# A change to a kernel

A Trainium2 kernel in raw Bass. Each change is traced through the code before it is run; then its result is given, and at the end why.

## The reference

~~~python
import numpy as np
import jax
import jax.numpy as jnp
def _softmax(x, axis=-1):
    return jax.nn.softmax(x, axis=axis)
def _gelu(x):
    return jax.nn.gelu(x, approximate=True)
def _silu(x):
    return jax.nn.silu(x)
def _sigmoid(x):
    return jax.nn.sigmoid(x)
def _layernorm(x, axis=-1, eps=1e-05):
    m = jnp.mean(x, axis=axis, keepdims=True)
    v = jnp.var(x, axis=axis, keepdims=True)
    return (x - m) / jnp.sqrt(v + eps)
def _scatter_add(tgt, idx, src, axis=0):
    return tgt.at[idx].add(src)
def _segment_sum(src, seg, n):
    return jax.ops.segment_sum(src, seg, n)
kernel_name = 'mk_gnn_resnorm_d2_gnn_r64_12c019'
def setup_inputs(seed: int=0):
    np.random.seed(seed)
    _w = jnp.asarray
    def _rec_inputs():
        import jax
        import jax.numpy as jnp
        _gk = jax.random.key(seed)
        x = 7.22e-05 + 1 * jax.random.normal(jax.random.fold_in(_gk, 1), (100000, 64), jnp.float32)
        src = jax.random.randint(jax.random.fold_in(_gk, 2), (50000,), 0, 100000, jnp.int32)
        dst = jnp.minimum((100000 * jax.random.uniform(jax.random.fold_in(_gk, 3), (50000,)) ** 2.0).astype(jnp.int32), 99999)
        _o = jnp.argsort(dst, stable=True)
        src = src[_o]
        dst = dst[_o]
        return (x, src, dst)
    x, src, dst = _rec_inputs()
    def _L0_gnn_setup():
        import jax, jax.numpy as jnp
        import numpy as np
        N = 2048
        IN_DIM = 64
        OUT_DIM = 64
        K = 6
        E = N * K
        key = jax.random.key(seed)
        k1, k2, k3, k4 = jax.random.split(key, 4)
        x = jax.random.normal(k1, (N, IN_DIM), dtype=jnp.float32)
        W = jax.random.normal(k2, (2 * IN_DIM, OUT_DIM), dtype=jnp.float32) / np.sqrt(2 * IN_DIM)
        b = jax.random.normal(k3, (OUT_DIM,), dtype=jnp.float32) * 0.01
        tgt = jnp.repeat(jnp.arange(N, dtype=jnp.int32), K)
        src = jax.random.randint(k4, (E,), 0, N, dtype=jnp.int32)
        edge_index = jnp.stack([tgt, src], axis=0)
        return {'x': x, 'W': W, 'b': b, 'edge_index': edge_index}
    _L0_gnn_all = _L0_gnn_setup()
    _L0_gnn_in = {k: v for k, v in _L0_gnn_all.items() if k in ('W', 'b')}
    del _L0_gnn_all
    def _L1_gnn_setup():
        import jax, jax.numpy as jnp
        import numpy as np
        N_NODES = 100000
        N_EDGES = 25000
        N_CHANNELS = 64
        HIDDEN_DIM = 32
        POLY_DEGREE = 5
        DEG_CLAMP = 1000000.0
        key = jax.random.key(seed)
        k1, k2, k3, k4, k5, k6 = jax.random.split(key, 6)
        x = jax.random.normal(k1, (N_NODES, N_CHANNELS), dtype=jnp.float32)
        edge_index = jax.random.randint(k2, (2, N_EDGES), 0, N_NODES, dtype=jnp.int32)
        fan1 = N_CHANNELS + 4
        W1 = jax.random.uniform(k3, (HIDDEN_DIM, fan1), jnp.float32, -1.0, 1.0) / np.sqrt(fan1)
        b1 = jax.random.uniform(k4, (HIDDEN_DIM,), jnp.float32, -1.0, 1.0) / np.sqrt(fan1)
        W2 = jax.random.uniform(k5, (POLY_DEGREE + 1, HIDDEN_DIM), jnp.float32, -1.0, 1.0) / np.sqrt(HIDDEN_DIM)
        b2 = jax.random.uniform(k6, (POLY_DEGREE + 1,), jnp.float32, -1.0, 1.0) / np.sqrt(HIDDEN_DIM)
        return {'x': x, 'edge_index': edge_index, 'W1': W1, 'b1': b1, 'W2': W2, 'b2': b2}
    _L1_gnn_all = _L1_gnn_setup()
    _L1_gnn_in = {k: v for k, v in _L1_gnn_all.items() if k in ('W1', 'b1', 'W2', 'b2')}
    del _L1_gnn_all
    return {'x': x, 'src': src, 'dst': dst, 'L0_gnn_W': _L0_gnn_in['W'], 'L0_gnn_b': _L0_gnn_in['b'], 'L1_gnn_W1': _L1_gnn_in['W1'], 'L1_gnn_b1': _L1_gnn_in['b1'], 'L1_gnn_W2': _L1_gnn_in['W2'], 'L1_gnn_b2': _L1_gnn_in['b2']}
def reference(x, src, dst, L0_gnn_W, L0_gnn_b, L1_gnn_W1, L1_gnn_b1, L1_gnn_W2, L1_gnn_b2):
    import jax
    import jax.numpy as jnp
    def _L0_gnn_ref(x, W, b, edge_index):
        import jax, jax.numpy as jnp
        import numpy as np
        N = 2048
        IN_DIM = 64
        OUT_DIM = 64
        K = 6
        E = N * K
        tgt = edge_index[0]
        src = edge_index[1]
        x_i = x[tgt]
        x_j = x[src]
        edge_feat = jnp.concatenate([x_i, x_j - x_i], axis=1)
        h = jax.nn.relu(edge_feat @ W + b)
        out = jax.ops.segment_max(h, tgt, num_segments=x.shape[0], indices_are_sorted=True)
        return jnp.maximum(out, 0.0)
    def _L1_gnn_ref(x, edge_index, W1, b1, W2, b2):
        import jax, jax.numpy as jnp
        import numpy as np
        N_NODES = 100000
        N_EDGES = 25000
        N_CHANNELS = 64
        HIDDEN_DIM = 32
        POLY_DEGREE = 5
        DEG_CLAMP = 1000000.0
        N, C = x.shape
        E = edge_index.shape[1]
        row, col = (edge_index[0], edge_index[1])
        deg = jax.ops.segment_sum(jnp.ones((E,), x.dtype), col, num_segments=N)
        deg_inv_sqrt = jnp.minimum(deg ** (-0.5), DEG_CLAMP)
        deg_inv_sqrt = jnp.where(jnp.isinf(deg_inv_sqrt), 0.0, deg_inv_sqrt)
        norm = deg_inv_sqrt[row] * deg_inv_sqrt[col]
        x_mean = x.mean(axis=0)
        stats = jnp.stack([x.mean(), x.std(ddof=1), jnp.asarray(N, x.dtype), jnp.asarray(E, x.dtype)])
        coeff_in = jnp.concatenate([x_mean, stats])
        h = jax.nn.relu(W1 @ coeff_in + b1)
        coeffs = jax.nn.softmax(W2 @ h + b2)
        result = coeffs[0] * x
        tx = x
        for k in range(1, POLY_DEGREE + 1):
            tx = jax.ops.segment_sum(norm[:, None] * tx[col], row, num_segments=N)
            result = result + coeffs[k] * tx
        return result
    edge_index = jnp.stack([src, dst])
    x = _layernorm(x + _L0_gnn_ref(x, L0_gnn_W, L0_gnn_b, edge_index), axis=-1)
    x = _layernorm(x + _L1_gnn_ref(x, edge_index, L1_gnn_W1, L1_gnn_b1, L1_gnn_W2, L1_gnn_b2), axis=-1)
    return x
_drawn_inputs = setup_inputs
def setup_inputs(seed=0):
    import zlib
    import numpy as np
    out = dict(_drawn_inputs(seed))
    spreads = {}
    factors = {'L0_gnn_b': 8.0}
    for name, (base, spread) in spreads.items():
        noise = np.random.default_rng([zlib.crc32(name.encode()), seed]).standard_normal(out[name].shape)
        drawn = base * np.exp(spread * noise) if base else spread * noise
        out[name] = jnp.asarray(drawn.astype(out[name].dtype))
    for name, factor in factors.items():
        out[name] = (out[name] * factor).astype(out[name].dtype)
    return out
~~~

## The kernel

This version passes the check below. Parts that the changes do not touch are left out, as marked.

~~~python
from contextlib import ExitStack, contextmanager
import concourse.bass as bass
from concourse import mybir
FP32, FP16, BF16 = mybir.dt.float32, mybir.dt.float16, mybir.dt.bfloat16
I32, U32, U8 = mybir.dt.int32, mybir.dt.uint32, mybir.dt.uint8
ALU = mybir.AluOpType
ACT = mybir.ActivationFunctionType
AX = mybir.AxisListType
ds = bass.ds
P = 128
N = 100000
C = 64
# ... lines 13 to 19 left out
NP = 125
NC = N // NP
NR = NC // 2
NROW = 2 * NP
BANK = 512
ET = 392
EB = ET // 4
QB = 50
GT = 4
GPOS = GT * P
NG = 100
NT = NG * GT
NPOS = NG * GPOS
assert E + 2 * GPOS <= NPOS
BLK = 4
# ... lines 35 to 40 stand in the diff
ROUNDS = 49
TAIL_W = (NPOS + P - ROUNDS * 1024) * 2 * C // P
SPLIT = (0, 112, NP)
def bc(ap, n):
    return ap.unsqueeze(2).to_broadcast([ap.shape[0], ap.shape[1], n])
@contextmanager
def semaphores(nc):
    held = []
    def sem(name):
        held.append(nc.alloc_semaphore(name))
        return held[-1]
    yield sem
# ... lines 53 to 56 left out
class Chain:
    def __init__(self, eng, sem):
        self.eng, self.sem, self.n = eng, sem, 0
    def __call__(self, instruction):
        instruction.then_inc(self.sem, 1)
        self.n += 1
        self.eng.wait_ge(self.sem, self.n)
def settle(eng, k, *values):
    for v in values:
        eng.lower_val(v)
    eng.wait_ge(k.begun, 1)
    return values
def node_dma(eng, sem, dst, src):
    for a, b in zip(SPLIT, SPLIT[1:]):
        eng.dma_start(dst(a, b), src(a, b)).then_inc(sem, 16)
def build(nc, x, src, dst, W0, b0, W1, b1, W2, b2, out):
    def dram(name, shape, dt):
        return nc.dram_tensor(name, shape, dt).ap()
    d = Names()
    d.x, d.src, d.dst, d.out = x, src, dst, out
    d.W0, d.b0, d.W1, d.b1, d.W2, d.b2 = W0, b0, W1, b1, W2, b2
    d.src_rows = dram("src_rows", [ET * P], FP32)
    d.hi_rows = dram("hi_rows", [ET * P], FP32)
    d.dst_hi_rows = dram("dst_hi_rows", [ET * P], FP32)
    d.rec = dram("rec", [REC, EXT], FP32)
    d.x_ext = dram("x_ext", [N + 1, EXT], FP32)
    d.nd = dram("nd", [N + 1, 4], FP32)
    d.x1 = dram("x1", [NPOS + P, C], FP32)
    d.tab = [dram(f"tab{t}", [NPOS + P, 2 * C], FP32) for t in range(2)]
    with ExitStack() as keep:
        def sb(name, shape, dt=FP32):
            return keep.enter_context(nc.sbuf_tensor(name, shape, dt))
        k = Names()
        k.ident, k.upper, k.ones = sb("ident", [P, P]), sb("upper", [P, P]), sb("ones", [P, P])
        k.iota = sb("iota", [P, NR], FP16)
        k.D, k.last, k.idle = sb("D", [NP, NC]), sb("last", [NP, NC]), sb("idle", [NP, NC])
        k.coef, k.eps, k.rounds = sb("coef", [P, 8]), sb("eps", [P, 1]), sb("rounds", [1, 5], I32)
        k.Wd, k.Wb = sb("Wd", [P, P]), sb("Wb", [EXT + 1, 2 * C])
        k.begun = nc.alloc_semaphore("begun")
        count_and_place(nc, d, k)
        with nc.sbuf_tensor("cont", [C, NPOS], U8) as cont, ExitStack() as scope:
            def sb(name, shape, dt=FP32):
                return scope.enter_context(nc.sbuf_tensor(name, shape, dt))
# ... lines 100 to 102 left out
            k.mean2, k.M2n = sb("mean2", [NP, NC]), sb("M2n", [NP, NC])
            with nc.psum_tensor("sums", [KN, BANK], FP32) as k.sums_ps:
# ... lines 105 to 111 left out
def count_and_place(nc, d, k):
    with ExitStack() as scope:
        def sb(name, shape, dt=FP32):
            return scope.enter_context(nc.sbuf_tensor(name, shape, dt))
        sem = scope.enter_context(semaphores(nc))
# ... lines 117 to 122 left out
        edge_x = sb("edge_x", [P, EB, 4, C])
        nd_pad = sb("nd_pad", [1, 4])
        wa, wb = sb("wa", [P, C]), sb("wb", [P, C])
        inn = sb("inn", [NP, NC])
        both = sb("both", [NP, NC])
        start = sb("start", [NP, 2, NC])
        front = scope.enter_context(ExitStack())
        def sb(name, shape, dt=FP32):
            return front.enter_context(nc.sbuf_tensor(name, shape, dt))
        cnt = sb("cnt", [NP, 3, NC])
        x_at = sb("x_at", [P, ET + 8], U32)
        lo8, power = sb("lo8", [P, BLK * P]), sb("power", [P, BLK * P])
        bit_weight = sb("bit_weight", [NP, 8])
# ... lines 136 to 142 stand in the diff
        vch, pch = sem("vch"), sem("pch")
        weights_in, blank_Wb = sem("weights_in"), sem("blank_Wb")
        with (nc.sbuf_tensor("ids", [P, 2, BLK, P], I32) as ids,
              nc.sbuf_tensor("id_rows", [P, 2, BLK, P], FP32) as rows,
              nc.sbuf_tensor("hirow", [P, 2, BLK, P], FP32) as hirow,
              nc.sbuf_tensor("bit", [P, BLK * P], FP32) as bit, nc.sbuf_tensor("high", [P, BLK * P], FP32) as high,
              nc.psum_tensor("tr_ps", [P, 4, BANK], FP32) as tr_ps, nc.Block() as block):
            @block.gpsimd
            def _(pool):
# ... lines 152 to 154 left out
                pool.memset(zeros[:], 0.0).then_inc(init, 1)
# ... lines 156 to 178 left out
            def _(act):
# ... lines 180 to 184 left out
                act.dma_start(k.Wb[EXT:EXT + 1, C:2 * C], d.b0.unsqueeze(0)).then_inc(weights_in, 16)
                act.wait_ge(const_ready, 1)
                act.dma_start(k.Wb[EXT - 1:EXT, 0:C], k.ones[0:1, 0:C]).then_inc(weights_in, 16)
                act.wait_ge(weights_in, 7 * 16)
            @block.vector
            def _(dve):
# ... lines 191 to 193 left out
                dve.memset(rec0[:, :, C:EXT], float(N)).then_inc(init, 1)
# ... lines 195 to 230 left out
            def _(sp):
                sp.wait_ge(ids_blank, 1)
                full = E // P
                for which, v in enumerate((d.src, d.dst)):
# ... lines 235 to 240 left out
                    sp.dma_start(ids[full - t:full - t + 1, which, BLK - 1, 0:E - full * P],
                                 v[full * P:E].unsqueeze(0)).then_inc(ids_ready, 16)
# ... lines 243 to 249 left out
        oh_ready, oh_used, far_done, dst_ready = (
            [sem(f"{nm}{s}") for s in range(2)] for nm in ("oh_ready", "oh_used", "far_done", "dst_ready"))
        zero_ready, counted, cch, fch, ych = sem("zero_ready"), sem("counted"), sem("cch"), sem("fch"), sem("ych")
        pref_in, pref_out = sem("pref_in"), sem("pref_out")
        n_fills = 16 * 5
        pairs = lambda *names: [[sem(f"{nm}{s}") for s in range(2)] for nm in names]
        at_ready, gathered, kept = pairs("at_ready_x", "gathered_x", "kept_x")
        with ExitStack() as inner:
            isb = lambda name, shape, dt=FP32: inner.enter_context(nc.sbuf_tensor(name, shape, dt))
# ... lines 259 to 263 left out
            at = isb("at_x", [P, 2, 2], U32)
# ... lines 265 to 268 left out
            def _(dve):
                dve.memset(zero[:], 0.0).then_inc(zero_ready, 1)
                with dve.Fori(0, EB // 2) as i:
                    for u in range(2):
                        dve.wait_ge(oh_used[u], i)
                        for j in range(4):
                            t = ds(i * 2 + u + j * EB, 1)
# ... lines 276 to 284 left out
            def _(pool):
                with pool.Fori(0, EB // 2) as i:
                    for s in range(2):
                        again, before = settle(pool, k, i + 1, i)
                        pool.wait_ge(at_ready[s], again)
                        pool.wait_ge(kept[s], before)
                        for j in range(2):
                            pool.indirect_dma_start(
                                out=rows_x[:, s, j, :], out_offset=None, in_=d.x,
                                in_offset=bass.IndirectOffsetOnAxis(ap=at[:, s, j:j + 1], axis=0),
                            ).then_inc(gathered[s], 16)
            @block.scalar
            def _(act):
                def fetch(i, s):
                    act.wait_ge(gathered[s], i * 32)
                    act.activation(at[:, s], x_at[:, ds(i * 8 + s * 4, 2)], ACT.Copy).then_inc(at_ready[s], 1)
                def dst_rows(i, u):
                    act.wait_ge(dst_ready[u], i)
                    for j in range(4):
                        last = act.activation(far[:, u, j], k.iota[:, 0:NROW], ACT.Abs, scale=-1.0,
                                              bias=hi[:, 1, ds(i * 2 + u + j * EB, 1)])
                    last.then_inc(far_done[u], 1)
                    act.wait_ge(far_done[u], i + 1)
                    act.wait_ge(oh_used[u], i)
                    act.activation(ohd[:, u], far[:, u], ACT.Relu, bias=1.0, scale=-1.0).then_inc(dst_ready[u], 1)
                for s in range(2):
                    fetch(0, s)
                act.wait_ge(init, 3)
                act.dma_start(d.nd[N:N + 1, :], nd_pad[:]).then_inc(fills, 16)
                act.dma_start(d.x_ext[N:N + 1, :], zeros[0:1, 0:EXT]).then_inc(fills, 16)
                act.dma_start(d.x1[ROUNDS * 1024:, :].rearrange("(p r) f -> p (r f)", p=P),
                              zeros[:, 0:TAIL_W // 2]).then_inc(fills, 16)
                for t in d.tab:
                    act.dma_start(t[ROUNDS * 1024:, :].rearrange("(p r) f -> p (r f)", p=P), zeros[:]).then_inc(fills, 16)
                with act.Fori(0, EB // 2) as i:
                    for s in range(2):
                        dst_rows(i, s)
                        fetch(i + 1, s)
                        act.activation(edge_x[:, ds(i * 2 + s, 1), 0:2].rearrange("p a j c -> p (a j) c"), rows_x[:, s],
                                       ACT.Copy).then_inc(kept[s], 1)
            @block.sync
# ... lines 326 to 334 stand in the diff
            def _(pe):
                pe.wait_ge(zero_ready, 1)
                for w in range(3):
                    for h in range(2):
                        pe.matmul(cps[w][:, h, 0:NR], zero[:, 0:NP], zero[:, 0:NR], start=True, stop=True)
                with pe.Fori(0, EB // 2) as i:
# ... lines 341 to 349 left out
                for u in range(2):
                    pe.wait_ge(oh_used[u], EB // 2)
# ... lines 352 to 355 left out
        flags_ready, zero_ready, acted = sem("flags_ready"), sem("zero_ready_f"), sem("acted")
        with ExitStack() as inner:
            isb = lambda name, shape, dt=FP32: inner.enter_context(nc.sbuf_tensor(name, shape, dt))
# ... lines 359 to 369 left out
            at = isb("at_y", [P, 2, 2], U32)
# ... lines 371 to 374 left out
            LAST = EB // 2 - 1
            @block.vector
            def _(dve):
                link = Chain(dve, fch)
                def hot_bytes(i, s):
                    dve.wait_ge(picked_flag[s], i)
                    dve.tensor_tensor(ohq[:, s], k.iota[:, 0:QB].unsqueeze(1).to_broadcast([P, 4, QB]),
                                      bc(lo8[:, ds(i * 8 + s * 4, 4)], QB), ALU.is_equal).then_inc(hotq[s], 1)
                def hot(i, s, *js):
                    for j in js:
                        dve.tensor_scalar(ohc[:, s, j], k.iota[:], lo[:, 0, ds(i * 8 + s * 4 + j, 1)], None, ALU.is_equal)
                def classify(i, s, ahead):
# ... lines 387 to 398 left out
                    dve.tensor_tensor(moved[:, s], byte[:, s], power[:, ds(i * 8 + s * 4, 4)], ALU.mult
# ... lines 400 to 410 left out
                    for j in range(4):
                        last = dve.tensor_scalar(ohp[:, s, j], k.iota[:, 0:NROW], hi[:, 0, ds(i * 8 + s * 4 + j, 1)],
# ... lines 413 to 417 left out
                link(dve.tensor_tensor(flags.rearrange("p (q b) -> p q b", b=8), flags.rearrange("p (q b) -> p q b", b=8),
                                       bit_weight[:].unsqueeze(1).to_broadcast([NP, 2 * QB, 8]), ALU.mult))
# ... lines 420 to 423 left out
                with dve.Fori(0, LAST) as i:
                    for s in range(2):
                        classify(i, s, True)
                for s in range(2):
                    classify(LAST, s, False)
# ... lines 429 to 431 left out
            def _(pool):
                with pool.Fori(0, EB // 2) as i:
                    for s in range(2):
                        again, before = settle(pool, k, i + 1, i)
                        pool.wait_ge(at_ready[s], again)
                        pool.wait_ge(kept[s], before)
                        for j in range(2):
                            pool.indirect_dma_start(
                                out=rows_x[:, s, j, :], out_offset=None, in_=d.x,
                                in_offset=bass.IndirectOffsetOnAxis(ap=at[:, s, j:j + 1], axis=0),
                            ).then_inc(gathered[s], 16)
            @block.scalar
            def _(act):
                def fetch(i, s):
                    act.wait_ge(gathered[s], i * 32)
                    act.activation(at[:, s], x_at[:, ds(i * 8 + s * 4 + 2, 2)], ACT.Copy).then_inc(at_ready[s], 1)
# ... lines 448 to 458 left out
                with act.Fori(0, EB // 2) as i:
                    for s in range(2):
                        rows(i, s)
                        fetch(i + 1, s)
                        act.activation(edge_x[:, ds(i * 2 + s, 1), 2:4].rearrange("p a j c -> p (a j) c"), rows_x[:, s],
                                       ACT.Copy).then_inc(kept[s], 1)
            @block.sync
            def _(sp):
                def load(i, s):
                    twice, = settle(sp, k, i * 2)
                    sp.wait_ge(dist_done[s], twice)
                    sp.dma_start(hibc[:, s], d.dst_hi_rows[ds(i * (2 * GPOS) + s * GPOS, GPOS)].partition_broadcast(P)
                                 ).then_inc(hi_in[s], 16)
                sp.wait_ge(init, 3)
                with sp.Fori(0, EB // 2) as i:
                    for s in range(2):
# ... lines 475 to 480 stand in the diff
                    pe.wait_ge(hiT_ready[s], i + 1)
                    pe.wait_ge(picked_flag[s], i)
                    for j in range(4):
                        for h in range(2):
# ... lines 485 to 499 left out
                with pe.Fori(0, LAST) as i:
# ... lines 501 to 503 left out
                look(LAST, 1)
                add(LAST, 0)
                add(LAST, 1)
                for s in range(2):
                    pe.wait_ge(added_f[s], EB // 2)
                pe.sem_inc(acted, 1)
        with ExitStack() as inner:
            isb = lambda name, shape, dt=FP32: inner.enter_context(nc.sbuf_tensor(name, shape, dt))
            cum, part1 = isb("cum", [NP, 3, NC]), isb("part1", [NP, 3, NC])
            act_in, onesc = start, isb("onesc", [NP, NC])
# ... lines 514 to 518 left out
            def _(dve):
                link = Chain(dve, ych)
                hs, hd = both[:], cnt[:, 2]
                dve.tensor_scalar(k.D[:], hd, 1e-12, None, ALU.max).then_inc(pref_in, 1)
# ... lines 523 to 532 left out
                link(dve.tensor_copy(tot[:], cum[:, :, NC - 1]))
# ... lines 534 to 555 left out
                link(dve.reciprocal(k.D[:], k.D[:]))
            @block.scalar
            def _(act):
                act.wait_ge(pref_in, 1)
                act.activation(k.D[:], k.D[:], ACT.Sqrt).then_inc(pref_out, 1)
# ... lines 561 to 566 left out
        two = lambda name: [sem(f"{name}{s}") for s in range(2)]
        rows_in, rows_used, dist_done, hiT_ready = two("rows_in"), two("rows_used"), two("dist_done"), two("hiT_ready")
        onehots, added, table_ready = two("onehots"), two("added"), two("table_ready")
        pos_ready = two("pos_ready")
        got, got_read = [sem(f"got{j}") for j in range(4)], [sem(f"got_read{j}") for j in range(4)]
# ... lines 572 to 579 stand in the diff
            dist = isb("dist", [NP, 2, GPOS])
            hiT = isb("hiT", [NP, 2, 2, GPOS], BF16)
            ohp = isb("ohp2", [P, 2, 4, NROW], BF16)
            ohc = isb("ohc2", [P, 2, 4, NR], BF16)
            table = isb("table", [NP, 2, 2, 2, NR], BF16)
            eye = isb("eye", [NP, 2, NP], BF16)
            eq = isb("eq", [P, 4, GPOS], BF16)
            picked = isb("picked", [P, 4, NR], BF16)
# ... lines 588 to 594 stand in the diff
            block = inner.enter_context(nc.Block())
# ... lines 596 to 612 stand in the diff
                    sp.wait_ge(dist_done[s], twice)
                    for to, of in ((hibc, d.hi_rows), (srcbc, d.src_rows)):
                        sp.dma_start(to[:, s], of[ds(i * GPOS + s * (ET // 2 * P), GPOS)].partition_broadcast(P)
# ... lines 616 to 639 stand in the diff
                def ranks(i, s):
                    dve.wait_ge(rows_in[s], i * 32 + 32)
                    for j in range(4):
                        t, n = ds(i * 4 + s * (ET // 2) + j, 1), (j + 1) * P
                        last = dve.scalar_tensor_tensor(eq[:, j, 0:n], srcbc[:, s, 0:n], recs[:, t, 1],
# ... lines 645 to 647 left out
                def hots(i, s):
                    dve.wait_ge(added[s], i)
                    for j in range(4):
                        t = ds(i * 4 + s * (ET // 2) + j, 1)
# ... lines 652 to 656 left out
                    dve.tensor_tensor(base[:, s], rank[:, s], pen[:, ds(i * 4 + s * (ET // 2), 4)], ALU.add
                                      ).then_inc(based[s], 1)
                def pick(i, s):
                    dve.wait_ge(onehots[s], i + 1)
                    for j in range(4):
                        dve.wait_ge(got[j], i * 2 + s + 1)
                        dve.scalar_tensor_tensor(picked[:, j], gps[j][:, 0:NR], 1.0, ohc[:, s, j],
                                                 ALU.mult, ALU.mult, accum_out=at[:, s, j:j + 1]
                                                 ).then_inc(got_read[j], 1)
                def positions(i, s):
# ... lines 667 to 670 left out
                    dve.tensor_tensor(pos[:, s], at[:, s], base[:, s], ALU.add).then_inc(pos_ready[s], 1)
# ... lines 672 to 682 left out
                dve.sem_inc(last_ready, 1)
# ... lines 684 to 687 left out
                with dve.Fori(1, LAST) as i:
                    for s in range(2):
                        turn(i, s)
                turn(LAST, 0)
                positions(LAST, 0)
                pick(LAST, 1)
                positions(LAST, 1)
            @block.tensor
            def _(pe):
# ... lines 697 to 708 left out
                with pe.Fori(0, EB // 2) as i:
# ... lines 710 to 730 left out
            def _(act):
                def rows(i, s):
                    act.wait_ge(rows_in[s], i * 32 + 32)
                    act.wait_ge(hiT_ready[1 - s], i + s)
                    for h in range(2):
                        act.activation(dist[:, h], hibc[0:NP, s], ACT.Abs, bias=part[0:NP, h:h + 1]
                                       ).then_inc(dist_done[s], 1)
# ... lines 738 to 751 stand in the diff
                    act.wait_ge(added[s], batches)
                    act.activation(table[:, s, 0], tps[s][:, :, 0:NR], ACT.Copy).then_inc(high_ready[s], 1)
                def low(s, batches):
                    act.wait_ge(low_left[s], batches + 1)
                    act.activation(table[:, s, 1], tps[s][:, :, 0:NR], ACT.Copy).then_inc(table_ready[s], 1)
                for sign in range(2):
                    act.activation(eye[:, sign], k.ident[0:NP, 0:NP], ACT.Copy, scale=1.0 - 2.0 * sign)
# ... lines 759 to 762 left out
                with act.Fori(0, LAST) as i:
# ... lines 764 to 766 left out
                        low(1 - s, i + s)
                        records(i, s)
                high(1, LAST)
                rows(LAST, 1)
                low(1, LAST)
# ... lines 772 to 783 stand in the diff
                pool.tensor_copy(nd_all[:, :, 1], k.last[:])
                link(pool.tensor_scalar(k.idle[:], k.last[:], float(ZERO_ROW), None, ALU.is_equal))
                pool.tensor_tensor(nd_all[:, :, 2], k.D[:], k.idle[:], ALU.mult).then_inc(nd_ready, 1)
                with pool.Fori(0, EB // 2) as i:
                    for s in range(2):
                        again, = settle(pool, k, i + 1)
                        pool.wait_ge(pos_ready[s], again)
                        pool.wait_ge(rec_ready[s], again)
                        for j in range(4):
                            pool.indirect_dma_start(
                                out=d.rec, out_offset=bass.IndirectOffsetOnAxis(ap=pos[:, s, j:j + 1], axis=0),
                                in_=rec[:, s, j, :], in_offset=None, bounds_check=REC - 1, oob_is_err=False,
                            ).then_inc(scattered[s], 16)
                for s in range(2):
                    pool.wait_ge(scattered[s], EB // 2 * 64)
# ... lines 799 to 823 left out
def edge_pass(nc, d, k):
    NS, NI = 4, NG // 4
    assert (NG - 2) * GPOS >= E and NG * KN == NC
    with ExitStack() as scope:
        def sb(nm, shape, dt=FP32):
            return scope.enter_context(nc.sbuf_tensor(f"{nm}_M", shape, dt))
        def ps(nm, shape, n=2):
            return [scope.enter_context(nc.psum_tensor(f"{nm}{s}_M", shape, FP32)) for s in range(n)]
        sem = scope.enter_context(semaphores(nc))
        def slots(*names):
            return [[sem(f"{nm}{s}_M") for s in range(NS)] for nm in names]
        rows = sb("rows", [P, NS, GT, EXT])
        behind = sb("behind", [P, NS, GT, 2])
        at = sb("at", [P, NS, GT, 2], U32)
        goes_on, ends = sb("goes_on", [P, NS, GT]), sb("ends", [P, NS, GT])
        nd = sb("nd", [P, NS, GT, 4])
        pair = sb("pair", [P, NS, GT, C + EXT])
        chunk = sb("chunk", [NP, NS, KN, C])
        st = sb("st", [P, NS, 2 * GT + KN, 6])
        total, delta, both, M2, std, rstd, shift = (
            sb(nm, [P, NS, 2 * GT + KN]) for nm in ("total", "delta", "both", "M2", "std", "rstd", "shift"))
        far_a, far_b = sb("far_a", [P, NS, GT]), sb("far_b", [P, NS, GT])
        idle_r = sb("idle_r", [NP, NS, KN])
        xT = sb("xT", [EXT + 1, 2, GPOS])
        srcs = sb("srcs", [C, NS, GPOS + 1])
# ... lines 849 to 851 left out
        u = sb("u", [P, NS, GT, C])
        row = sb("row", [P, NS, GT, C])
        far_sum = sb("far_sum", [P, NS, GT, 2 * C])
        zero = sb("zero", [P, BANK], BF16)
        zT, vT, pT = ps("zT", [EXT, BANK], 1)[0], ps("vT", [2 * C, BANK]), ps("pT", [P, BANK])
        back = ps("back", [P, GT, P])
# ... lines 858 to 865 left out
        zeroed, begun = sem("zeroed_M"), sem("begun_M")
        block = scope.enter_context(nc.Block())
        FAR_ST, U_ST, CH_ST = slice(0, GT), slice(GT, 2 * GT), slice(2 * GT, 2 * GT + KN)
# ... lines 869 to 874 left out
        def tiles(i, s):
            return ds(i * (NS * GT) + s * GT, GT)
        def columns(i, s):
            return ds(i * (NS * KN) + s * KN, KN)
        def records(table, i, s):
            return table[ds(i * (NS * GPOS) + s * GPOS, GPOS), :].rearrange("(j p) f -> p j f", p=P)
# ... lines 881 to 883 left out
        def _(sp):
            by_column = d.x.rearrange("(p c) f -> p c f", c=NC)
            def load(i, s):
                before, = settle(sp, k, i)
                sp.wait_ge(far_ready[s], before)
                at = i * (NS * GPOS) + s * GPOS
                sp.dma_start(rows[:, s], d.rec[ds(at + 1, GPOS), :].rearrange("(j p) f -> p j f", p=P)
                             ).then_inc(loaded[s], 16)
                with nc.allow_non_contiguous_dma(reason="two ids of each record"):
                    sp.dma_start(behind[:, s], d.rec[ds(at + 2, GPOS), C:EXT].rearrange("(j p) f -> p j f", p=P)
                                 ).then_inc(loaded[s], 16)
                sp.wait_ge(chunk_summed[s], before)
                node_dma(sp, chunk_in[s], lambda a, b: chunk[a:b, s], lambda a, b: by_column[a:b, columns(i, s), :])
# ... lines 897 to 900 left out
        def _(pool):
            def gather(i, s):
                again, before = settle(pool, k, i + 1, i)
                pool.wait_ge(ids_ready[s], again)
                pool.wait_ge(u_done[s], before)
                for j in range(GT):
                    pool.indirect_dma_start(
                        out=nd[:, s, j, :], out_offset=None, in_=d.nd,
                        in_offset=bass.IndirectOffsetOnAxis(ap=at[:, s, j, 0:1], axis=0),
                    ).then_inc(nd_in[s], 16)
                for j in range(GT):
                    pool.indirect_dma_start(
                        out=pair[:, s, j, C:C + EXT], out_offset=None, in_=d.x_ext,
                        in_offset=bass.IndirectOffsetOnAxis(ap=at[:, s, j, 1:2], axis=0),
                    ).then_inc(src_in[s], 16)
            turns(pool, NI - 1, NS, (0, gather))
        @block.tensor
        def _(pe):
            def product(i, s):
                pe.wait_ge(xT_ready[s], i + 1)
                two_before(pe, i, s, max_done)
                pe.matmul(vT[s % 2][:], k.Wb[:], xT[:, s % 2], start=True, stop=True).then_inc(vT_done[s], 1)
            def turn_back(i, s):
                settle(pe, k)
# ... lines 925 to 929 left out
                for j in range(GT):
# ... lines 931 to 934 left out
            def turn(i, s):
                rows_in, = settle(pe, k, i * 32 + 32)
# ... lines 937 to 941 left out
                for j in range(GT):
                    last = pe.transpose(zT[:, j * P:(j + 1) * P], rows[:, s, j, :], k.ident[:])
                last.then_inc(zT_done[s], 1)
            def combine(i, s):
                src_rows, = settle(pe, k, i * (GT * 16) + GT * 16)
# ... lines 947 to 950 left out
                for j in range(GT):
                    last = pe.transpose(pT[s % 2][:, j * P:(j + 1) * P], pair[:, s, j, 0:2 * C], k.ident[:])
                last.then_inc(pT_done[s], 1)
            def sum_chunk(i, s):
                settle(pe, k)
# ... lines 956 to 958 left out
            def sum_rows(i, s):
                settle(pe, k)
                pe.wait_ge(row_ready[s], i + 1)
                pe.matmul(k.sums_ps[0:GT, 0:GT * C], ends[:, s], row[:, s].rearrange("p j c -> p (j c)"),
# ... lines 963 to 965 left out
            pe.matmul(k.sums_ps[:], zero[:, 0:KN], zero[:], start=True, stop=True)
# ... lines 967 to 970 left out
        def _(act):
            def source(i, s):
# ... lines 973 to 976 left out
                act.activation(srcs[:, s, 0:1], srcs[:, prev, GPOS:], ACT.Copy)
                act.activation(srcs[:, s, 1:], vT[s % 2][0:C, :], ACT.Copy).then_inc(srcs_ready[s], 1)
# ... lines 979 to 985 left out
            def turned(i, s):
                act.wait_ge(zT_done[s], i + 1)
                two_before(act, i, s, vT_done)
                act.activation(xT[0:EXT, s % 2], zT[:], ACT.Copy).then_inc(xT_ready[s], 1)
            def pair_turned(i, s):
                act.wait_ge(pT_done[s], i + 1)
                two_before(act, i, s, back_done)
                act.activation(pairT[C:, s % 2], pT[s % 2][C:, :], ACT.Copy).then_inc(pairT_ready[s], 1)
            def give_sums(i, s):
                act.wait_ge(u_done[s], i + 1)
                act.wait_ge(sum_away[s], i * 32)
                act.activation(far_sum[:, s, :, 0:C], back[s % 2][:, :, 0:C], ACT.Copy).then_inc(far_back[s], 1)
# ... lines 998 to 1004 left out
            def make_rows(i, s):
# ... lines 1006 to 1014 left out
                act.dma_start(records(d.x1, i, s), row[:, s]).then_inc(row_away[s], 16)
# ... lines 1016 to 1023 left out
        def _(dve):
# ... lines 1025 to 1029 left out
            dve.memset(xT[C:EXT + 1, :, :], 1.0).then_inc(begun, 1)
            dve.memset(zero[:], 0.0).then_inc(zeroed, 1)
            dve.wait_ge(begun, 1)
            def ids(i, s):
                dve.wait_ge(loaded[s], i * 32 + 32)
                dve.wait_ge(src_in[s], i * (GT * 16))
                dve.tensor_copy(at[:, s], rows[:, s, :, C:EXT]).then_inc(ids_ready[s], 1)
# ... lines 1037 to 1040 left out
            def far_factors(i, s):
                dve.wait_ge(shift_done[s], i + 1)
                dve.wait_ge(nd_in[s], i * (GT * 16) + GT * 16)
# ... lines 1044 to 1125 left out
def mixing(nc, d, k):
    F = C + 4
    with ExitStack() as own:
        def sb(nm, shape):
            return own.enter_context(nc.sbuf_tensor(nm, shape, FP32))
# ... lines 1131 to 1137 left out
        sem = own.enter_context(semaphores(nc))
        w_in, vch, to_pe, of_pe, to_act, of_act = (
            sem(x) for x in ("c_w_in", "c_vch", "c_to_pe", "c_of_pe", "c_to_act", "c_of_act"))
        cps = own.enter_context(nc.psum_tensor("c_ps", [P, BANK], FP32))
        wide = own.enter_context(nc.psum_tensor("c_wide", [1, BANK], FP32))
# ... lines 1143 to 1145 left out
        def _(sp):
            sp.dma_start(w1[:], d.W1).then_inc(w_in, 16)
            sp.dma_start(b1[:], d.b1.unsqueeze(1)).then_inc(w_in, 16)
            sp.dma_start(b2[:], d.b2.unsqueeze(0)).then_inc(w_in, 16)
# ... lines 1150 to 1152 left out
        def _(dve):
            link = Chain(dve, vch)
            dve.tensor_tensor(blocks[:].rearrange("p (a c) -> p a c", c=C), k.sums_ps[:].rearrange("p (a c) -> p a c", c=C),
                              bc(k.ident[0:KN, 0:KN], C), ALU.mult).then_inc(to_pe, 1)
# ... lines 1157 to 1218 left out
        def _(pe):
            pe.wait_ge(to_pe, 1)
            pe.matmul(wide[:], k.ones[0:KN, 0:1], blocks[:], start=True, stop=True).then_inc(of_pe, 1)
# ... lines 1222 to 1230 left out
HT = 2
# ... lines 1232 to 1236 left out
def sum_pass(nc, d, k, name, coef, gather, chunks, store=None):
    NS = 4
    first = coef == 5
    width = C if first else 2 * C
    with ExitStack() as scope:
        def sb(nm, shape, dt=FP32):
            return scope.enter_context(nc.sbuf_tensor(f"{nm}_{name}", shape, dt))
        def ps(nm, shape):
            return [scope.enter_context(nc.psum_tensor(f"{nm}{s}_{name}", shape, FP32)) for s in range(NS)]
        sem = scope.enter_context(semaphores(nc))
        def slots(*names):
            return [[sem(f"{nm}{s}_{name}") for s in range(NS)] for nm in names]
        at = sb("at", [P, NS, HT], U32)
        rows = sb("rows", [P, NS, HT, width])
        own = sb("own", [P, NS, HT, C])
        value = sb("value", [P, NS, HT, C])
# ... lines 1253 to 1260 left out
        blank = sem(f"blank_{name}")
# ... lines 1262 to 1271 left out
        def _(pool):
            n = rounds(pool)
            with pool.Fori(0, n) as i:
                for s in range(NS):
                    again, before = settle(pool, k, i + 1, i)
                    pool.wait_ge(at_ready[s], again)
                    pool.wait_ge(z_ready[s], before)
# ... lines 1279 to 1284 left out
        def _(act):
            by_column = (d.x.rearrange("(p c) f -> p c f", c=NC), d.out.rearrange("(p c) f -> p c f", c=NC))
# ... lines 1287 to 1305 left out
        def _(dve):
# ... lines 1307 to 1309 left out
            def fetch(i, s):
                dve.wait_ge(gathered[s], i * (HT * 16))
                dve.tensor_copy(at[:, s], k.nd[:, position_tiles(i, s), 1]).then_inc(at_ready[s], 1)
# ... lines 1313 to 1317 left out
            def weigh(i, s):
                dve.wait_ge(zT_done[s], i)
                if first:
                    dve.wait_ge(gathered[s], i * (HT * 16) + HT * 16)
                    of, weight = rows, k.nd[:, position_tiles(i, s), 0]
                else:
                    dve.wait_ge(value_ready[s], i + 1)
                    of, weight = value, k.nd[:, position_tiles(i, s), 3]
                dve.tensor_tensor(z[:, s], of[:, s], bc(weight, C), ALU.mult).then_inc(z_ready[s], 1)
# ... lines 1327 to 1333 left out
            def give_back(i, s):
                dve.wait_ge(backT_done[s], i + 1)
                dve.wait_ge(away[s], i * leaves)
                of, to = backT[s][:, 0:HT * C], back[:, s].rearrange("p j c -> p (j c)")
                if first:
                    dve.wait_ge(own_in[s], i * 16 + 16)
                    dve.tensor_tensor(to, of, own[:, s].rearrange("p j c -> p (j c)"), ALU.add).then_inc(back_ready[s], 1)
                else:
                    dve.tensor_copy(to, of).then_inc(back_ready[s], 1)
# ... lines 1343 to 1347 left out
        def _(pe):
            def turn(i, s):
                again, before = settle(pe, k, i + 1, i)
                pe.wait_ge(z_ready[s], again)
                pe.wait_ge(scanned[s], before)
# ... lines 1353 to 1355 left out
            def turn_back(i, s):
                again, before = settle(pe, k, i + 1, i)
                pe.wait_ge(scanned[s], again)
                pe.wait_ge(back_ready[s], before)
# ... lines 1360 to 1365 left out
        def _(sp):
            def load(i, s):
                before, = settle(sp, k, i)
                sp.wait_ge(back_ready[s], before)
                sp.dma_start(own[:, s], position_rows(d.tab[0][:, 0:C], i, s)).then_inc(own_in[s], 16)
            def give(i, s):
                again, = settle(sp, k, i + 1)
                sp.wait_ge(back_ready[s], again)
# ... lines 1374 to 1383 left out
def last_pass(nc, d, k):
    NS = 4
    with ExitStack() as scope:
        def sb(nm, shape, dt=FP32):
            return scope.enter_context(nc.sbuf_tensor(f"{nm}_L", shape, dt))
        def ps(nm, shape):
            return [scope.enter_context(nc.psum_tensor(f"{nm}{s}_L", shape, FP32)) for s in range(NS)]
        sem = scope.enter_context(semaphores(nc))
        def slots(*names):
            return [[sem(f"{nm}{s}_L") for s in range(NS)] for nm in names]
        at, to = sb("at", [P, NS, HT], U32), sb("to", [P, NS, HT], U32)
        rows = sb("rows", [P, NS, HT, 2 * C])
        own, row = sb("own", [P, NS, HT, C]), sb("row", [P, NS, HT, C])
        value, z = sb("value", [P, NS, HT, C]), sb("z", [P, NS, HT, C])
# ... lines 1398 to 1408 left out
        blank = sem("blank_L")
# ... lines 1410 to 1418 left out
        def _(sp):
            def load(i, s):
                before, = settle(sp, k, i)
                sp.wait_ge(y_done[s], before)
                sp.dma_start(own[:, s], position_rows(d.tab[0][:, 0:C], i, s)).then_inc(own_in[s], 16)
                sp.dma_start(row[:, s], position_rows(d.x1, i, s)).then_inc(own_in[s], 16)
# ... lines 1425 to 1432 left out
        def _(pool):
            def gather_group(i, s):
                again, before = settle(pool, k, i + 1, i)
                pool.wait_ge(at_ready[s], again)
                pool.wait_ge(z_ready[s], before)
# ... lines 1438 to 1442 left out
            def scatter_group(i, s):
                again, = settle(pool, k, i + 1)
                pool.wait_ge(to_ready[s], again)
                pool.wait_ge(res_ready[s], again)
# ... lines 1447 to 1460 left out
        def _(act):
            def target(i, s):
                act.wait_ge(away[s], i * (HT * 16))
                act.activation(to[:, s], k.to[:, position_tiles(i, s)], ACT.Copy).then_inc(to_ready[s], 1)
# ... lines 1465 to 1484 left out
        def _(dve):
# ... lines 1486 to 1491 left out
            def fetch(i, s):
                dve.wait_ge(gathered[s], i * (HT * 16))
                dve.tensor_copy(at[:, s], k.nd[:, position_tiles(i, s), 1]).then_inc(at_ready[s], 1)
# ... lines 1495 to 1562 left out
        def _(pe):
            def turn(i, s):
                again, before = settle(pe, k, i + 1, i)
                pe.wait_ge(z_ready[s], again)
                pe.wait_ge(scanned[s], before)
# ... lines 1568 to 1570 left out
            def turn_back(i, s):
                again, before = settle(pe, k, i + 1, i)
                pe.wait_ge(scanned[s], again)
                pe.wait_ge(ahead_ready[s], before)
# ... lines 1575 to 1595 left out
~~~

## The check

Each version is built for the chip and then run in the instruction-level simulator with its race detector on. The run must end, and the outputs must be finite and agree with the reference within bounds. A version can fail by a data race, a semaphore race, a deadlock, NaN or inf, wrong values, a read of memory that it has not written, or a refusal by the build. The simulator fills memory that was never written with NaN and refuses most reads of bytes that still belong to an earlier tile. The race detector takes semaphore waits and drains, with what follows from them, as order. Queue order serves between TensorE's matmuls and transposes, except in the row-tile case below; on another engine it does not order a compute instruction's write after an earlier compute instruction's read, whatever the distance. It also counts as data races, when nothing orders them, two engines on one PSUM bank and 32-partition quadrant, reads included; two matmuls from different row tiles of one tiling mode into one bank and quadrant; and two Pool instructions in which different Q7 cores both read or both write the same 16 partitions, the cores being counted from each operand's start partition. A wait on an engine's compute instruction covers its earlier compute instructions. Most reads of SBUF or PSUM bytes last written under another tensor's name are refused, padding included.

## Change 1, to the kernel above

~~~diff
--- before.py
+++ after.py
@@ -35,6 +35,7 @@
 ZERO_ROW = NPOS
 REC = 408 * P
 REC_W = 17
+X_FILLS, XROWS = 2 * 24, 2048
 EXT = C + 2
 KN = 8
 NCH = NC // KN
@@ -136,7 +137,7 @@
         zeros = sb("zeros", [P, TAIL_W])
         rec0 = sb("rec0", [P, REC_W, EXT])
         init = sem("init")
-        fills, rec_filled = sem("fills"), sem("rec_filled")
+        fills, rec_filled, x_filled = sem("fills"), sem("rec_filled"), sem("x_filled")
         const_ready, ids_ready, ids_blank = sem("const_ready"), sem("ids_ready"), sem("ids_blank")
         rows_ready, rows_stored = sem("rows_ready"), sem("rows_stored")
         tr_done, tr_free, keys_ready = sem("tr_done"), sem("tr_free"), sem("keys_ready")
@@ -326,9 +327,13 @@
             def _(sp):
                 parts = d.rec.rearrange("(p a r) f -> p a (r f)", p=P, r=REC_W)
                 sp.wait_ge(init, 3)
+                sp.dma_start(d.x_ext[X_FILLS * XROWS:N, 0:C], d.x[X_FILLS * XROWS:N, :]).then_inc(x_filled, 16)
                 with sp.Fori(0, REC // P // REC_W) as c:
                     done, = settle(sp, k, c)
                     sp.wait_ge(kept[0], done)
+                    for half in range(2):
+                        at = ds(c * (2 * XROWS) + half * XROWS, XROWS)
+                        sp.dma_start(d.x_ext[at, 0:C], d.x[at, :]).then_inc(x_filled, 16)
                     sp.dma_start(parts[:, ds(c, 1), :], rec0[:].rearrange("p r f -> p (r f)").unsqueeze(1)
                                  ).then_inc(rec_filled, 16)
             @block.tensor
@@ -475,6 +480,7 @@
                         load(i, s)
                 sp.wait_ge(rec_filled, REC // P // REC_W * 16)
                 sp.wait_ge(fills, n_fills)
+                sp.wait_ge(x_filled, (X_FILLS + 1) * 16)
             @block.tensor
             def _(pe):
                 def look(i, s):
@@ -572,8 +578,8 @@
         rec_ready, scattered, based = two("rec_ready"), two("scattered"), two("based")
         seeded, high_ready, low_left = sem("seeded"), two("high_ready"), two("low_left")
         lch, nch = sem("lch"), sem("nch")
-        wide_in, wide_ready, wide_stored = two("wide_in"), two("wide_ready"), two("wide_stored")
-        wide_blank, last_ready, nd_ready, nd_stored = sem("wide_blank"), sem("last_ready"), sem("nd_ready"), sem("nd_stored")
+        D_stored = two("D_stored")
+        last_ready, nd_ready, nd_stored = sem("last_ready"), sem("nd_ready"), sem("nd_stored")
         with ExitStack() as inner:
             isb = lambda name, shape, dt=FP32: inner.enter_context(nc.sbuf_tensor(name, shape, dt))
             hibc, srcbc = isb("hibc", [P, 2, GPOS]), isb("srcbc", [P, 2, GPOS])
@@ -588,7 +594,6 @@
             at, rank, base = isb("at", [P, 2, 4]), isb("rank", [P, 2, 4]), isb("base", [P, 2, 4])
             pos = isb("pos", [P, 2, 4], U32)
             rec = isb("rec_sb", [P, 2, 4, EXT])
-            wide = isb("wide", [NP, 2, KN, EXT])
             nd_all = isb("nd_all", [NP, NC, 4])
             tps = [inner.enter_context(nc.psum_tensor(f"tps{s}", [NP, 2, BANK], FP32)) for s in range(2)]
             gps = [inner.enter_context(nc.psum_tensor(f"gps{j}", [P, BANK], FP32)) for j in range(4)]
@@ -596,17 +601,11 @@
             LAST = EB // 2 - 1
             @block.sync
             def _(sp):
-                by_column = (d.x.rearrange("(p c) f -> p c f", c=NC), d.x_ext[0:N, :].rearrange("(p c) f -> p c f", c=NC))
-                def widen(i, s):
-                    before, = settle(sp, k, i * 32)
-                    sp.wait_ge(wide_stored[s], before)
+                D_column = d.x_ext[0:N, C:C + 1].rearrange("(p c) f -> p c f", c=NC)
+                def factor(i, s):
                     cols = ds(i * (2 * KN) + s * KN, KN)
-                    node_dma(sp, wide_in[s], lambda a, b: wide[a:b, s, :, 0:C], lambda a, b: by_column[0][a:b, cols, :])
-                def widened(i, s):
-                    again, = settle(sp, k, i + 1)
-                    sp.wait_ge(wide_ready[s], again)
-                    cols = ds(i * (2 * KN) + s * KN, KN)
-                    node_dma(sp, wide_stored[s], lambda a, b: by_column[1][a:b, cols, :], lambda a, b: wide[a:b, s])
+                    with nc.allow_non_contiguous_dma(reason="one value of each row"):
+                        sp.dma_start(D_column[:, cols, :], k.D[:, cols].unsqueeze(2)).then_inc(D_stored[s], 16)
                 def rows(i, s):
                     before, twice = settle(sp, k, i, i * 2)
                     sp.wait_ge(rows_used[s], before)
@@ -616,24 +615,18 @@
                                      ).then_inc(rows_in[s], 16)
                 for s in range(2):
                     rows(0, s)
-                sp.wait_ge(wide_blank, 1)
-                for s in range(2):
-                    widen(0, s)
                 with sp.Fori(0, LAST) as i:
                     for s in range(2):
                         rows(i + 1, s)
-                        widened(i, s)
-                        widen(i + 1, s)
+                        factor(i, s)
                 for s in range(2):
-                    widened(LAST, s)
-                    widen(LAST + 1, s)
-                for s in range(2):
-                    widened(LAST + 1, s)
+                    factor(LAST, s)
+                    factor(LAST + 1, s)
                 sp.wait_ge(nd_ready, 1)
                 sp.dma_start(d.nd[0:N, :].rearrange("(p c) f -> p (c f)", c=NC), nd_all[:].rearrange("p c f -> p (c f)")
                              ).then_inc(nd_stored, 16)
                 for s in range(2):
-                    sp.wait_ge(wide_stored[s], (EB // 2 + 1) * 32)
+                    sp.wait_ge(D_stored[s], (EB // 2 + 1) * 16)
                 sp.wait_ge(nd_stored, 16)
             @block.vector
             def _(dve):
@@ -738,14 +731,10 @@
                     act.wait_ge(dist_done[s], i * 2 + 2)
                     act.wait_ge(added[s], i)
                     act.activation(hiT[:, s], dist[:], ACT.Relu, bias=1.0, scale=-1.0).then_inc(hiT_ready[s], 1)
-                def factor(i, s):
-                    act.wait_ge(wide_in[s], i * 32 + 32)
-                    act.activation(wide[:, s, :, C], k.D[:, ds(i * (2 * KN) + s * KN, KN)], ACT.Copy).then_inc(wide_ready[s], 1)
                 def records(i, s):
                     act.wait_ge(scattered[s], i * 64)
                     act.activation(rec[:, s, :, 0:C], edge_x[:, ds(i + s * (EB // 2), 1)]
                                    .rearrange("p a j c -> p (a j) c"), ACT.Copy)
-                    factor(i, s)
                     act.activation(rec[:, s, :, C:EXT], recs[:, ds(i * 4 + s * (ET // 2), 4), :], ACT.Copy
                                    ).then_inc(rec_ready[s], 1)
                 def high(s, batches):
@@ -772,12 +761,9 @@
                 records(LAST, 0)
                 high(0, LAST + 1)
                 records(LAST, 1)
-                for s in range(2):
-                    factor(LAST + 1, s)
             @block.gpsimd
             def _(pool):
                 link = Chain(pool, nch)
-                pool.memset(wide[:, :, :, C:EXT], 0.0).then_inc(wide_blank, 1)
                 pool.tensor_copy(nd_all[:, :, 0], k.D[:])
                 pool.tensor_tensor(nd_all[:, :, 3], k.D[:], k.D[:], ALU.mult)
                 pool.wait_ge(last_ready, 1)
~~~

### Trace

1. The hunks in order.
- Adds `X_FILLS, XROWS = 2 * 24, 2048`: 48 and 2048.
- Adds semaphore `x_filled`.
- First counting block, sync queue: one tail DMA and two DMAs per trip copy `d.x` into `d.x_ext[.., 0:C]`, DRAM to DRAM.
- Second block, sync queue: final wait on `x_filled`.
- Placement block: `wide_in`, `wide_ready`, `wide_stored`, `wide_blank` go; `D_stored[0..1]` come.
- SBUF tile `wide` `[NP, 2, KN, EXT]` goes.
- `widen` and `widened` are replaced by a sync `factor` that stores `k.D` into `x_ext` column `C`.
- Loop calls and final waits change to `D_stored`.
- Scalar `factor` goes, with its call in `records`.
- The closing scalar `factor` calls and `pool.memset(wide[:, :, :, C:EXT], 0.0)` go.

2. Constants. `NC = 100000 // 125 = 800`, `EXT = 66`, `EB = 98`, `EB // 2 = 49`, `LAST = 48`, `KN = 8`. The fill loop runs `REC // P // REC_W = 408 // 17 = 24` trips.

3. Do the copies cover rows 0..N-1 of columns 0..63? `at = ds(c * 4096 + half * 2048, 2048)`.
- c=0: rows 0..2047 and 2048..4095.
- c=1: rows 4096..8191.
- c=12: rows 49152..53247.
- c=23: rows 94208..98303.
- Tail: `48 * 2048 = 98304` up to 99999, 1696 rows.
The ranges are disjoint and complete. Both sides are FP32, so no cast is asked of the sync queue. Destination runs are 256 bytes; 2048 rows over 16 engines give 128 runs each, and 1696 = 16 × 106. The Trainium skill, "DMA: Bandwidth & Descriptors", puts the limit at 65,535 descriptors per engine, far above this.

4. Count on `x_filled`. 48 + 1 = 49 DMAs give 784. The wait is `(X_FILLS + 1) * 16 = 784`. That page warns that a partial count on a shared semaphore can be met by other DMAs; here the sole wait is the full total, which every increment must contribute to. All 49 are issued by the sync queue before it reaches that wait. `x_filled` is made beside `fills` and `rec_filled`, in the same `sem` scope, so the second block still holds it.

5. Neighbours of the new DMAs. The row N fill `act.dma_start(d.x_ext[N:N + 1, :], zeros[0:1, 0:EXT])` touches row 100000 only, and the copies stop at 99999. `d.x` is also read by the Pool gathers, reads against reads in DRAM. The pacing wait `sp.wait_ge(kept[0], done)` needs 0..23, and the scalar loop raises `kept[0]` 49 times without waiting on `x_filled`, so there is no cycle. The added `at` uses the loop value `c` after `settle`; whether registers suffice is not decided by any printed line.

6. The new `factor` on sync. `cols = ds(i * 16 + s * 8, 8)`.
- i=0: columns 0..7, 8..15.
- i=1: 16..31.
- i=24: 384..399.
- i=47, the last loop trip: 752..767.
- After the loop, i=48: 768..783; i=49: 784..799.
All 800 columns are written once. Source `k.D[:, cols].unsqueeze(2)` is `[125, 8, 1]`, and `D_column[:, cols, :]` is `[125, 8, 1]`, node `p * 800 + c`, the same map the old `by_column` used. The partition sits in dim 0. There are 1000 four-byte runs, permitted by `allow_non_contiguous_dma`; the largest divisor of 125 up to 16 is 5, so 200 per engine. Per slot 48 + 2 = 50 DMAs give 800, and the wait is `(49 + 1) * 16 = 800`.

7. Is `k.D` final before the moved read? Its last printed writer is `link(dve.reciprocal(k.D[:], k.D[:]))` in the previous block, with a wait on its own completion. In the placement block `pool.tensor_copy(nd_all[:, :, 0], k.D[:])` only reads it. The hand-over between blocks is in lines left out, and so is any later writer; the wait `D_stored[s] >= 800` retires the reads before the sync queue leaves the block. Column 64 and columns 0..63 are different bytes, and `x_filled >= 784` precedes the column stores on the same queue, so these writes are ordered as well.

8. Waits that left with the removed code.
- `wide_stored`, `wide_ready`, `wide_blank` on sync: all guarded `wide`, which is gone.
- `act.wait_ge(wide_in[s], i * 32 + 32)`: it told the scalar engine about earlier sync progress. `records` still opens with `act.wait_ge(scattered[s], i * 64)`, the 4 × 16 of the previous scatter from `rec[:, s]`, and `rec_ready[s]` rides on the second activation, which by the check's rule covers the first.
- Through `wide_ready`, sync learned that scalar had reached `records(i, s)`. Its reloads of `hibc` and `srcbc` keep `rows_used[s]` and `dist_done[s]`, the direct guards.
The printed remaining waits guard `rec`, `hibc` and `srcbc`.

9. Who writes each column of `x_ext`? The tensor is `[N + 1, EXT]`, 66 wide. Before the change the store was `by_column[1][a:b, cols, :]` from `wide[a:b, s]`, all 66 columns: 0..63 from `x`, 64 from `k.D`, and 65 from `pool.memset(wide[:, :, :, C:EXT], 0.0)`. After it, the copies write `0:C` and `D_column` writes `C:C + 1`. Column 65 is written only in row N. No added line writes column 65 of rows 0..99999; those 100000 words stay as never-written memory, which the simulator fills with NaN.

10. Is column 65 read? In `edge_pass` the gather is `out=pair[:, s, j, C:C + EXT]`, `in_=d.x_ext`, offset on axis 0: whole rows of 66. The indices come from `dve.tensor_copy(at[:, s], rows[:, s, :, C:EXT])`, second id, a node number for real records and N for the padding that `rec0` was set to. The first group, i=0, s=0, holds real records, so the first such gather reads column 65 of rows below N. It lands at `pair[..., 129]`.

11. Does that NaN travel? The printed reader is `pe.transpose(pT[..], pair[:, s, j, 0:2 * C], k.ident[:])`, indices 0..127. Index 128 holds the D factor and 129 the unwritten word. The vector code that reads the factor, after `far_factors`, is left out, so a use of 129 cannot be shown or excluded. The other route into TensorE, `rows[:, s, j, :]`, comes from `d.rec`, whose 66 columns `records` and `rec0` still write. On printed lines the NaN is read from DRAM, parked in SBUF and not computed on.

12. Weighing. Counts, coverage of columns 0..64, operand legality and ordering hold in steps 3 to 8. The one fault shown is certain on every schedule: the first `x_ext` gather reads a column that lost its only writer. The check lists a read of unwritten memory as a failure, and this read comes before any arithmetic on the word. Two other readings remain. The simulator may let a DMA carry the NaN fill, and then the version passes if index 129 is dead; or the NaN is noticed in `pair` on the way. The forecast is a failure at that gather, as a read of never-written memory.

Verdict before the run: it reads memory that it has not written, or goes out of bounds (chance of passing: 42 in 100).

### Result

The version produced NaN or inf.

~~~text
NonfiniteError: x_ext has 128 nan elements, 1.5151515151515151% of the runs that the gather moves
~~~

## Trying a fix

Steps 9 and 10 found this fault. The message's 128 NaN elements are one per gathered row of 66, and 1/66 is its 1.515 percent: column 65 of `x_ext`. Zeros stored there from `zeros`, under `x_filled`, supply the lost half of `wide` without restoring it.

~~~diff
--- before.py
+++ after.py
@@ -329,4 +329,9 @@
                 sp.wait_ge(init, 3)
                 sp.dma_start(d.x_ext[X_FILLS * XROWS:N, 0:C], d.x[X_FILLS * XROWS:N, :]).then_inc(x_filled, 16)
+                spare = d.x_ext[0:N, C + 1:EXT].rearrange("(p c) f -> p c f", c=NC)
+                with nc.allow_non_contiguous_dma(reason="the unused value of each row"):
+                    for a in range(0, NC, NC // 16):
+                        sp.dma_start(spare[:, a:a + NC // 16, :], zeros[0:NP, a:a + NC // 16].unsqueeze(2)
+                                     ).then_inc(x_filled, 16)
                 with sp.Fori(0, REC // P // REC_W) as c:
                     done, = settle(sp, k, c)
@@ -481,5 +486,5 @@
                 sp.wait_ge(rec_filled, REC // P // REC_W * 16)
                 sp.wait_ge(fills, n_fills)
-                sp.wait_ge(x_filled, (X_FILLS + 1) * 16)
+                sp.wait_ge(x_filled, (X_FILLS + 1 + 16) * 16)
             @block.tensor
             def _(pe):
~~~

Sixteen stores of 50 columns cover all 800 columns on 125 partitions, so every node row gets its last word. `zeros` is 1152 wide and `init` guards its memset. The count becomes 65 DMAs, 1040, and the wait asks for all of it before `zeros` is released. Each store has 6250 short runs, 1250 per engine when five divide 125. The risks are a limit on such runs and a later fault that the NaN hid. Chance of passing: 85 in 100.

The patched version passed the check.

The run confirms that zeros in column 65 of rows 0 to 99999 let the gathers and the rest pass; the patched version was not run on a chip. It removes the reported fault, since the DRAM words are written again, at the price of 16 more DMAs. If no left-out line reads index 129 of `pair`, the zeros change no output and serve the check alone. "the lost half of `wide`" is false: column 65 is one of 66. `zeros` is entered on `front`, as `cnt` is, and the later block that reads `cnt[:, 2]` shows that this stack is still open at the wait.

## Why change 1 failed

The deciding rule comes from the message: a NaN among the runs that a gather moves stops the run, whether or not a later line uses the word. Before the change, `pool.memset(wide[:, :, :, C:EXT], 0.0)` and the store of whole rows from `wide` protected these lines.

On a chip (not run) the gather would carry a stale word into index 129 of `pair`. No printed line computes on it, so likely only the checker objects.

The trace in hindsight. The forecast of a failure was right, at the right line and for the real cause; the kind of failure was misnamed. Steps 9 and 10 decided it. Step 12 is false in "as a read of never-written memory": the run reported a NonfiniteError. Its alternative, "noticed in `pair`", named the wrong tensor. The result settles that the gather does not carry the NaN fill silently, so step 11's "parked in SBUF and not computed on" left out that the gather itself is checked. Whether a left-out line reads index 129 stays open, since the patched version gives it zeros as before the change. Steps 5, 7 and 11 rested on unprinted lines or builder behaviour; the patched version keeps the change's DMAs, adds the sixteen zero stores and raises the count of the `x_filled` wait to match, and it passes. No second fault showed.

To carry over. When a staged full-width store into a DRAM table is replaced by direct stores of column ranges, list the writer of every column and compare it with the row width that each gather moves. A padding column of a float DRAM table that lost its memset and its store is reported as NaN at the gather, even when no printed line computes on it.
